# A change to a kernel

A Trainium2 kernel in Tile. Each change is traced through the code before it is run; then its result is given, and at the end why.

## The inputs

From the reference program:

~~~python
kernel_name = 'mk_adaln_ffn_d1_seqx_r2_d1fd78'
~~~

The reference program's inputs, by name, type and shape:

~~~text
x: float32 [8, 512, 1024]
cond_2048: float32 [8, 1024]
L0_cond_Wq: float32 [512, 512]
L0_cond_Wk: float32 [512, 512]
L0_cond_Wv: float32 [512, 512]
L0_cond_b: float32 [1]
L0_ffn_weight: int8 [1024, 1024]
L0_ffn_w_scale: float32 [1024, 1]
L0_ffn_bias: float32 [1024]
~~~

## The kernel

This version passes the check below.

~~~python
import math
from contextlib import ExitStack
import concourse.bass as bass
import concourse.tile as tile
from concourse import mybir
from concourse.masks import make_identity
from concourse._compat import with_exitstack
F32 = mybir.dt.float32
F16 = mybir.dt.float16
BF = mybir.dt.bfloat16
I8 = mybir.dt.int8
I32 = mybir.dt.int32
F32R = mybir.dt.float32r
AF = mybir.ActivationFunctionType
ALU = mybir.AluOpType
AX = mybir.AxisListType
PSUM = bass.MemoryType.PSUM
P = 128
DH = 32
HG = P // DH
HALF = 512
NEG = 1e30
HIGH = 3.0e38
ROUND = 12582912.0
EPS = 1e-7
@with_exitstack
def kernel_body(
    ctx: ExitStack,
    tc: tile.TileContext,
    x: bass.AP,
    cond: bass.AP,
    condT: bass.AP,
    wqT: bass.AP,
    wkT: bass.AP,
    wvT: bass.AP,
    att_b: bass.AP,
    w8T: bass.AP,
    w_scale: bass.AP,
    bias: bass.AP,
    out: bass.AP,
):
    nc = tc.nc
    B, C, T = x.shape
    N = out.shape[2]
    NG = C // P
    NT = T // P
    NH = T // HALF
    HN = HALF // P
    n_groups = B * NG
    n_halves = n_groups * NH
    n_steps = n_halves * NT
    SG = NH * NT
    UH = HG * HN
    NOT_SUMMED = 2
    SCALE = 1.0 / math.sqrt(DH)
    const = ctx.enter_context(tc.tile_pool(name="const", bufs=1))
    xpool = ctx.enter_context(tc.tile_pool(name="x", bufs=5))
    mpool = ctx.enter_context(tc.tile_pool(name="mask", bufs=2))
    qkpool = ctx.enter_context(tc.tile_pool(name="qk", bufs=2))
    stack = ctx.enter_context(tc.tile_pool(name="stack", bufs=4))
    epool = ctx.enter_context(tc.tile_pool(name="e", bufs=3))
    small = ctx.enter_context(tc.tile_pool(name="small", bufs=2))
    work = ctx.enter_context(tc.tile_pool(name="work", bufs=1))
    ps_s = ctx.enter_context(tc.tile_pool(name="ps_s", bufs=2, space=PSUM))
    ps_m = ctx.enter_context(tc.tile_pool(name="ps_m", bufs=1, space=PSUM))
    ps_av = ctx.enter_context(tc.tile_pool(name="ps_av", bufs=1, space=PSUM))
    ps_job = ctx.enter_context(tc.tile_pool(name="ps_job", bufs=1, space=PSUM))
    early = ["projections"]
    def bank(name, dtype=F32, shape=(P, HALF)):
        if early[0] == "projections":
            return ps_s.tile(list(shape), dtype, tag="s", name=name)
        return ps_job.tile(list(shape), dtype, tag="job", name=name)
    x_sb = {}
    def load_x(b, c):
        x_sb[b, c] = xpool.tile([P, T], F32, tag="x", name=f"x_{b}_{c}")
        nc.sync.dma_start(x_sb[b, c], x[b, c * P : (c + 1) * P, :])
    w_qk = {}
    def load_w(i, which):
        cols = slice(i % NG * P, (i % NG + 1) * P)
        name, src = (("wq", wqT), ("wk", wkT))[which]
        w = const.tile([P, NG, P], F32, tag=name, name=f"{name}_{i}")
        nc.sync.dma_start(w, src[:, cols].rearrange("(c p) o -> p c o", p=P))
        w_qk[i, which] = w
    wv_sb = const.tile([P, NG, C], F32, tag="wv", name="wv")
    load_w(0, 0)
    load_x(0, 0)
    load_x(0, 1)
    nb = const.tile([P, 1], F32, tag="nb", name="nb")
    nc.sync.dma_start(nb, att_b[0].partition_broadcast(P))
    cT = const.tile([P, B, NT], F32, tag="cT", name="cT")
    nc.sync.dma_start(cT, condT)
    nc.vector.tensor_scalar(nb, nb, NEG, None, ALU.add)
    ident = const.tile([P, P], BF, tag="ident", name="ident")
    make_identity(nc, ident)
    ones_b = const.tile([P, P], BF, tag="ones_b", name="ones_b")
    nc.gpsimd.memset(ones_b, 1.0)
    ones_f = const.tile([P, DH], F32, tag="ones_f", name="ones_f")
    nc.gpsimd.memset(ones_f, 1.0)
    rounding = const.tile([P, 2], F32, tag="rounding", name="rounding")
    nc.gpsimd.memset(rounding[:, 0:1], ROUND)
    nc.gpsimd.memset(rounding[:, 1:2], -ROUND)
    parts = []
    for a in range(2):
        part = const.tile([P, HN, HG, DH], BF, tag=f"part{a}", name=f"part{a}")
        nc.gpsimd.memset(part, 0.0)
        parts.append(part)
    w8_sb = const.tile([P, NT, N], BF, tag="w8", name="w8_sb")
    ws_sb = const.tile([P, N], F32, tag="ws", name="ws_sb")
    bias_sb = const.tile([P, N], F32, tag="bias", name="bias_sb")
    def load_ffn():
        nc.sync.dma_start(ws_sb, w_scale[0].partition_broadcast(P))
        nc.sync.dma_start(bias_sb, bias[0].partition_broadcast(P))
        for k in range(NT):
            w8 = work.tile([P, N // 4], I32, tag=("o", "o16")[k % 2], name=f"w8raw_{k}")
            nc.sync.dma_start(w8, w8T[k * P : (k + 1) * P, :])
            nc.gpsimd.tensor_copy(w8_sb[:, k, :], w8.bitcast(I8))
    masks = {}
    def load_mask(b):
        raw = work.tile([P, T], F32, tag="xr", name=f"mask_{b}")
        nc.sync.dma_start(raw, cond[b].partition_broadcast(P))
        masks[b] = raw
    def prepare_mask(b, step):
        if step == 0:
            raw = masks[b]
            top = mpool.tile([P, 1], F32, tag="top", name=f"top_{b}")
            nc.vector.tensor_reduce(top, raw, AX.X, ALU.max)
            less = mpool.tile([P, 1], F32, tag="less", name=f"less_{b}")
            nc.vector.tensor_scalar(less, top, -1.0, None, ALU.mult)
            kbias = mpool.tile([P, NT], F32, tag="kbias", name=f"kbias_{b}")
            nc.vector.tensor_scalar(kbias, cT[:, b, :], top, nb, ALU.subtract, ALU.mult)
            row = mpool.tile([P, T], BF, tag="row", name=f"row_{b}")
            masks[b] = row, top, kbias, raw, less
        elif step == 1:
            _, _, _, raw, less = masks[b]
            nc.scalar.activation(raw, raw, AF.Identity, bias=less)
        else:
            row, _, _, raw, _ = masks[b]
            nc.scalar.activation(row, raw, AF.Copy, scale=nb)
    full = {}
    splits = {}
    def project(i, which, h, part):
        b, g = divmod(i, NG)
        name = "qk"[which]
        w = w_qk[i, which]
        cols = slice(h * HALF, (h + 1) * HALF)
        if part == 0:
            jobs[name] = bank(f"{name}ps_{i}_{h}")
        acc = jobs[name]
        for c in range(part * NG // 2, (part + 1) * NG // 2):
            nc.tensor.matmul(acc, w[:, c, :], x_sb[b, c][:, cols], start=(c == 0), stop=(c == NG - 1))
        if part == 0:
            return
        if h == 0:
            high = work.tile([P, T], F32R, tag=f"{name}h", name=f"{name}h_{i}")
            low = work.tile([P, T], F32R, tag=f"{name}l", name=f"{name}l_{i}")
            splits[i, which] = high, low
        high, low = splits[i, which]
        f = qkpool.tile([P, HALF], F32, tag=f"{name}{h}", name=f"{name}f_{i}_{h}")
        full[i, which, h] = f
        top = masks[b][1]
        for dst in (high[:, cols], f):
            if which == 0:
                nc.scalar.activation(dst, acc, AF.Copy, scale=top)
            else:
                nc.scalar.copy(dst, acc)
        def rest():
            if which == 0:
                nc.vector.scalar_tensor_tensor(
                    low[:, cols], acc, top, high[:, cols].bitcast(F32), ALU.mult, ALU.subtract
                )
            else:
                nc.vector.tensor_tensor(
                    low[:, cols], acc, high[:, cols].bitcast(F32), ALU.subtract
                )
        later.append(rest)
    v_sb = {}
    def project_v(i, h, part):
        b, g = divmod(i, NG)
        HK = NT // 2
        if part == 0:
            jobs["v"] = bank(f"vps_{i}_{h}", shape=(P, HK, P))
        if h == 0 and part == 0:
            v_sb[i] = work.tile([P, NT, P], F32, tag="v", name=f"v_{i}", bufs=2)
        acc = jobs["v"]
        for t in range(part * HK // 2, (part + 1) * HK // 2):
            k = h * HK + t
            for c in range(NG):
                nc.tensor.matmul(
                    acc[:, t, :],
                    x_sb[b, c][:, k * P : (k + 1) * P],
                    wv_sb[:, c, g * P : (g + 1) * P],
                    start=(c == 0),
                    stop=(c == NG - 1),
                )
        if part == 1:
            nc.scalar.copy(v_sb[i][:, h * HK : (h + 1) * HK, :], acc)
    stacks = {}
    def stack_head(i, j, which):
        order = ((0, 0, 1, 1), (0, 1, 0, 1))[which]
        high_low = splits[i, which]
        s = stack.tile([P, T], F32R, tag="qk"[which], name=f"{'qk'[which]}s_{i}_{j}")
        for a, part in enumerate(order):
            nc.sync.dma_start(
                s[a * DH : (a + 1) * DH, :].bitcast(F32),
                high_low[part][j * DH : (j + 1) * DH, :].bitcast(F32),
            )
        stacks[i, j, which] = s
    tops = {}
    def maxima(k):
        X, u = divmod(k, UH)
        i, h = divmod(X, NH)
        j, n = divmod(u, HN)
        q, kk = stacks[i, j, 0], stacks[i, j, 1]
        row = masks[i // NG][0]
        if u == 0:
            tops[X] = small.tile([P, HN, HG], F32, tag="tops", name=f"tops_{X}")
        pool, tag = (ps_s, "s") if early[0] and k % 3 else (ps_m, "m")
        acc = pool.tile([P, NH, HALF], F32, tag=tag, name=f"mps_{k}")
        n0 = h * HN + n
        for a in range(NH):
            nc.tensor.matmul(
                acc[:, a, :],
                q[:, n0 * P : (n0 + 1) * P],
                kk[:, a * HALF : (a + 1) * HALF],
                start=True,
                stop=True,
            )
        rest = work.tile([P, T], BF, tag="rest", name=f"rest_{k}")
        nc.vector.tensor_tensor_reduce(
            out=rest,
            in0=acc.rearrange("p h t -> p (h t)"),
            in1=row,
            scale=-1.0,
            scalar=HIGH,
            op0=ALU.add,
            op1=ALU.min,
            accum_out=tops[X][:, n, j : j + 1],
        )
    shifts = {}
    def split_tops(X):
        left = tops.pop(X)
        part = parts[X % 2]
        for s in range(3):
            piece = part[:, :, :, s]
            nc.gpsimd.tensor_copy(piece, left)
            if s < 2:
                nc.gpsimd.tensor_tensor(left, left, piece, ALU.subtract)
    def place_tops(X):
        tr = bank(f"trps_{X}", BF, (P, HN, P))
        for n in range(HN):
            nc.tensor.transpose(tr[:, n, :], parts[X % 2][:, n].rearrange("p j r -> p (j r)"), ident)
        shifts[X] = small.tile([P, HN, P], BF, tag="shift", name=f"shift_{X}")
        nc.vector.tensor_copy(shifts[X], tr)
    exps = {}
    sums = {}
    def scores(s):
        X, kc = divmod(s, NT)
        i, h = divmod(X, NH)
        kbias = masks[i // NG][2]
        q = full[i, 0, h]
        kh, k0 = divmod(kc, HN)
        k = full[i, 1, kh]
        shift = shifts[X].rearrange("p n t -> p (n t)")
        accs = [ps_s.tile([P, 2, HALF], F32, tag="s", name=f"sps_{s}_{a}") for a in range(2)]
        for j in range(HG):
            r = slice(j * DH, (j + 1) * DH)
            nc.tensor.matmul(
                accs[j // 2][:, j % 2, :], ones_b[r, :], shift[r, :], start=True, stop=False
            )
        for j in range(HG):
            r = slice(j * DH, (j + 1) * DH)
            nc.tensor.matmul(
                accs[j // 2][:, j % 2, :],
                k[r, k0 * P : (k0 + 1) * P],
                q[r, :],
                start=False,
                stop=True,
            )
        e = epool.tile([P, HG, HALF], F32, tag="e", name=f"e_{s}")
        for a, acc in enumerate(accs):
            nc.scalar.activation(
                e[:, 2 * a : 2 * a + 2, :], acc, AF.Exp, bias=kbias[:, kc : kc + 1], scale=SCALE
            )
        exps[s] = e
    def add_up(s):
        X, kc = divmod(s, NT)
        if kc == 0 or s >= n_steps - NOT_SUMMED:
            return
        if kc == 1:
            sums[X] = work.tile([P, HG, HALF], F32, tag="sum", name=f"sum_{X}", bufs=2)
        other = exps[s - 1] if kc == 1 else sums[X]
        pieces = HG if s % SG in (10, 15) else 1
        for a in range(pieces):
            js = slice(a * HG // pieces, (a + 1) * HG // pieces)
            nc.gpsimd.tensor_tensor(sums[X][:, js, :], other[:, js, :], exps[s][:, js, :], ALU.add)
    accs_av = {}
    ys = {}
    def product(s):
        X, kc = divmod(s, NT)
        i, h = divmod(X, NH)
        if kc == 0:
            accs_av[X] = ps_av.tile([P, HALF], F32, tag="av", name=f"av_{X}")
        for j in range(HG):
            r = slice(j * DH, (j + 1) * DH)
            nc.tensor.matmul(
                accs_av[X][r, :],
                v_sb[i][:, kc, r],
                exps[s][:, j, :],
                start=(kc == 0),
                stop=(kc == NT - 1),
            )
        if kc == NT - 1:
            if h == 0:
                ys[i] = work.tile([P, T], F32, tag="y", name=f"y_{i}", bufs=2)
            nc.scalar.copy(ys[i][:, h * HALF : (h + 1) * HALF], accs_av.pop(X))
    dens = {}
    def denominators(X):
        acc = bank(f"dps_{X}")
        terms = [sums.pop(X)]
        if X == n_halves - 1:
            terms += [exps[s] for s in range(n_steps - NOT_SUMMED, n_steps)]
        for a, term in enumerate(terms):
            for j in range(HG):
                nc.tensor.matmul(
                    acc[j * DH : (j + 1) * DH, :],
                    ones_f,
                    term[:, j, :],
                    start=(a == 0),
                    stop=(a == len(terms) - 1),
                )
        dens[X] = work.tile([P, HALF], F32, tag="den", name=f"den_{X}")
        nc.vector.tensor_copy(dens[X], acc)
    def normalise(X, step):
        i, h = divmod(X, NH)
        d = dens[X]
        if step < HN:
            piece = d[:, step * P : (step + 1) * P]
            nc.vector.reciprocal(piece, piece)
        else:
            y = ys[i][:, h * HALF : (h + 1) * HALF]
            nc.vector.tensor_tensor(y, y, d, ALU.mult)
    quants = {}
    def quantise(i, step):
        y = ys[i]
        if step == 0:
            scale = small.tile([P, 1], F32, tag="scale", name=f"scale_{i}")
            nc.vector.tensor_reduce(scale, y, AX.X, ALU.max, apply_absolute_value=True)
            nc.vector.tensor_scalar(scale, scale, EPS, 1.0 / 127.0, ALU.max, ALU.mult)
            inv = small.tile([P, 1], F32, tag="inv", name=f"inv_{i}")
            nc.vector.reciprocal(inv, scale)
            quants[i] = inv, scale
        elif step == 1:
            nc.scalar.activation(y, y, AF.Identity, bias=rounding[:, 0:1], scale=quants[i][0])
        else:
            qt = work.tile([P, T], BF, tag="qt", name=f"qt_{i}")
            nc.scalar.activation(qt, y, AF.Identity, bias=rounding[:, 1:2])
            del ys[i]
            quants[i] = qt, quants[i][1]
    outs = {}
    def turn(i):
        qt, scale = quants.pop(i)
        tr = bank(f"qtps_{i}", BF, (P, NT, P))
        for k in range(NT):
            nc.tensor.transpose(tr[:, k, :], qt[:, k * P : (k + 1) * P], ident)
        qT = work.tile([P, NT, P], BF, tag="qT", name=f"qT_{i}")
        later.append(
            lambda: nc.vector.tensor_scalar(qT, tr, -128.0, 127.0, ALU.max, ALU.min)
        )
        outs[i] = qT, scale
    def linear(i, h):
        b, g = divmod(i, NG)
        if h == 0:
            xr = work.tile([P, T], F32, tag="xr", name=f"xr_{i}")
            nc.sync.dma_start(xr, x[b, g * P : (g + 1) * P, :])
            o = work.tile([P, N], F32, tag="o", name=f"o_{i}")
            o16 = work.tile([P, N], F16, tag="o16", name=f"o16_{i}")
            outs[i] += xr, o, o16
        qT, scale, xr, o, o16 = outs[i]
        cols = slice(h * HALF, (h + 1) * HALF)
        acc = bank(f"fps_{i}_{h}")
        for k in range(NT):
            nc.tensor.matmul(acc, qT[:, k, :], w8_sb[:, k, cols], start=(k == 0), stop=(k == NT - 1))
        def rest():
            nc.vector.scalar_tensor_tensor(
                o[:, cols], acc, scale, ws_sb[:, cols], ALU.mult, ALU.mult
            )
        def finish():
            nc.gpsimd.tensor_tensor(o16[:, cols], o[:, cols], bias_sb[:, cols], ALU.add)
            nc.gpsimd.tensor_tensor(o[:, cols], o16[:, cols], xr[:, cols], ALU.add)
            if h == NH - 1:
                nc.sync.dma_start(out[b, g * P : (g + 1) * P, :], o)
                del outs[i]
        later.append(rest)
        next_step.append(finish)
    ctx.enter_context(
        tc.manual_schedule(
            engines={
                mybir.EngineType.PE,
                mybir.EngineType.DVE,
                mybir.EngineType.Activation,
                mybir.EngineType.Pool,
            }
        )
    )
    jobs = {}
    later = []
    next_step = []
    def flush(items):
        while items:
            items.pop(0)()
    LEAD = 1
    Q0 = 13 - 2 * SG
    def group(i):
        return 0 <= i < n_groups
    def half(X):
        return 0 <= X < n_halves
    def before_units(i, slot):
        if slot == 6 and group(i - 1):
            denominators(2 * i - 1)
        if slot == 12 and group(i):
            denominators(2 * i)
        if slot in (7, 15):
            X = 2 * i + (1 if slot == 7 else 2)
            if half(X):
                place_tops(X)
    def between_units(i, slot):
        if slot in (13, 14) and group(i + 2):
            project(i + 2, 0, 0, slot - 13)
        if slot in (0, 1) and group(i + 1):
            project(i + 1, 0, 1, slot)
        if 2 <= slot < 6 and group(i + 1):
            h, part = divmod(slot - 2, 2)
            project(i + 1, 1, h, part)
        if 8 <= slot < 12 and group(i + 1):
            h, part = divmod(slot - 8, 2)
            project_v(i + 1, h, part)
        if slot == 15 and group(i - 1):
            turn(i - 1)
        if slot in (6, 12) and group(i - 2):
            linear(i - 2, slot // 12)
    def after_units(i, slot):
        if 6 <= slot <= 10 and group(i - 1):
            normalise(2 * i - 1, slot - 6)
        if slot >= 12 and group(i):
            normalise(2 * i, slot - 12)
        if slot == 0 and group(i - 1):
            normalise(2 * i - 2, 4)
        if 11 <= slot <= 13 and group(i - 1):
            quantise(i - 1, slot - 11)
        if group(i + 1):
            b, g = divmod(i + 1, NG)
            if slot in (1, 2, 4, 6):
                stack_head(i + 1, (slot + 1) // 2 if slot > 1 else 0, 0)
            if slot in (5, 6):
                stack_head(i + 1, slot - 5, 1)
                if slot == 6:
                    stack_head(i + 1, 2, 1)
                    stack_head(i + 1, 3, 1)
            if slot in (2, 6) and group(i + 2):
                load_w(i + 2, slot // 6)
            if g == NG - 2 and slot == 13 and b + 1 < B:
                load_mask(b + 1)
            if g == NG - 1 and b + 1 < B:
                if slot < 3:
                    prepare_mask(b + 1, slot)
                if slot == 7:
                    load_x(b + 1, 0)
                if slot == 11:
                    for c in range(1, NG):
                        load_x(b + 1, c)
    load_mask(0)
    load_x(0, 2)
    load_x(0, 3)
    load_w(0, 1)
    for step in range(3):
        prepare_mask(0, step)
    for s in range(Q0, n_steps):
        i, slot = divmod(s, SG)
        if s == -NT - LEAD:
            early[0] = "maxima"
        if s == 0:
            early[0] = None
        if s >= 0:
            scores(s)
        k = 2 * (s + NT + LEAD)
        units = 0 <= k < n_halves * UH
        late = s % NT == NT - 1
        if late and units:
            maxima(k)
        if s >= 1:
            product(s - 1)
        if late and half((s + 1) // NT):
            split_tops((s + 1) // NT)
        flush(next_step)
        if late and s >= 1:
            add_up(s - 1)
        if s >= 0 and s % NT != NT - 2:
            add_up(s)
        before_units(i, slot)
        if units and not late:
            maxima(k)
        between_units(i, slot)
        if units:
            maxima(k + 1)
        flush(later)
        after_units(i, slot)
        if s == 8 - SG:
            load_ffn()
        if s == 3 - SG:
            nc.sync.dma_start(wv_sb, wvT.rearrange("(c p) o -> p c o", p=P))
    last = n_groups - 1
    product(n_steps - 1)
    normalise(2 * last, 4)
    denominators(2 * last + 1)
    for step in range(5):
        normalise(2 * last + 1, step)
    linear(last - 1, 0)
    quantise(last, 0)
    flush(later)
    linear(last - 1, 1)
    for step in range(1, 3):
        quantise(last, step)
    flush(later)
    flush(next_step)
    turn(last)
    flush(later)
    for h in range(NH):
        linear(last, h)
        flush(later)
        flush(next_step)
def kernel(
    x,
    cond_2048,
    L0_cond_Wq,
    L0_cond_Wk,
    L0_cond_Wv,
    L0_cond_b,
    L0_ffn_weight,
    L0_ffn_w_scale,
    L0_ffn_bias,
):
    import numpy as np
    import concourse.bacc as bacc
    from concourse.bass_utils import run_bass_kernel_spmd as run
    x = np.asarray(x)
    cond = np.asarray(cond_2048)
    B, C, T = x.shape
    n_out = np.asarray(L0_ffn_weight).shape[0]
    ins = {
        "x": x,
        "cond": cond,
        "condT": cond.reshape(B, T // P, P).transpose(2, 0, 1),
        "wqT": np.asarray(L0_cond_Wq).T,
        "wkT": np.asarray(L0_cond_Wk).T,
        "wvT": np.asarray(L0_cond_Wv).T,
        "att_b": np.asarray(L0_cond_b).reshape(1, 1),
        "w8T": np.ascontiguousarray(np.asarray(L0_ffn_weight).T).view(np.int32),
        "w_scale": np.asarray(L0_ffn_w_scale).reshape(1, n_out),
        "bias": np.asarray(L0_ffn_bias).reshape(1, n_out),
    }
    nc = bacc.Bacc("TRN2", target_bir_lowering=False, num_devices=1)
    arrays, args = {}, []
    for name, a in ins.items():
        a = np.ascontiguousarray(a)
        arrays[f"in_{name}"] = a
        args.append(
            nc.dram_tensor(
                f"in_{name}", a.shape, mybir.dt.from_np(a.dtype), kind="ExternalInput"
            ).ap()
        )
    args.append(nc.dram_tensor("out_0", (B, C, n_out), F32, kind="ExternalOutput").ap())
    with tile.TileContext(nc) as tc:
        kernel_body(tc, *args)
    r = run(nc, [arrays], core_ids=[0])
    return r.results[0]["out_0"]
~~~

## The check

Each version is built for the chip and then run in the instruction-level simulator with its race detector on. The run must end, and the outputs must be finite and agree with the reference within bounds. A version can fail by a data race, a semaphore race, a deadlock, NaN or inf, wrong values, a read of memory that it has not written, or a refusal by the build. The simulator fills memory that was never written with NaN and refuses most reads of bytes that still belong to an earlier tile. Tile gives a tile its slot at its first write; tiles of one tag take their slots in the order in which the code first writes them, while other ready work may be reordered; a deadlock over slots is found when the kernel is built.

## Change 1, to the kernel above

~~~diff
--- before.py
+++ after.py
@@ -51,7 +51,7 @@
     n_steps = n_halves * NT
     SG = NH * NT
     UH = HG * HN
-    NOT_SUMMED = 2
+    last = n_groups - 1
     SCALE = 1.0 / math.sqrt(DH)
     const = ctx.enter_context(tc.tile_pool(name="const", bufs=1))
     xpool = ctx.enter_context(tc.tile_pool(name="x", bufs=5))
@@ -65,10 +65,8 @@
     ps_m = ctx.enter_context(tc.tile_pool(name="ps_m", bufs=1, space=PSUM))
     ps_av = ctx.enter_context(tc.tile_pool(name="ps_av", bufs=1, space=PSUM))
     ps_job = ctx.enter_context(tc.tile_pool(name="ps_job", bufs=1, space=PSUM))
-    early = ["projections"]
+    early = [True]
     def bank(name, dtype=F32, shape=(P, HALF)):
-        if early[0] == "projections":
-            return ps_s.tile(list(shape), dtype, tag="s", name=name)
         return ps_job.tile(list(shape), dtype, tag="job", name=name)
     x_sb = {}
     def load_x(b, c):
@@ -82,9 +80,12 @@
         nc.sync.dma_start(w, src[:, cols].rearrange("(c p) o -> p c o", p=P))
         w_qk[i, which] = w
     wv_sb = const.tile([P, NG, C], F32, tag="wv", name="wv")
-    load_w(0, 0)
+    load_w(0, 1)
     load_x(0, 0)
     load_x(0, 1)
+    load_w(0, 0)
+    load_x(0, 2)
+    load_x(0, 3)
     nb = const.tile([P, 1], F32, tag="nb", name="nb")
     nc.sync.dma_start(nb, att_b[0].partition_broadcast(P))
     cT = const.tile([P, B, NT], F32, tag="cT", name="cT")
@@ -127,15 +128,16 @@
             less = mpool.tile([P, 1], F32, tag="less", name=f"less_{b}")
             nc.vector.tensor_scalar(less, top, -1.0, None, ALU.mult)
             kbias = mpool.tile([P, NT], F32, tag="kbias", name=f"kbias_{b}")
-            nc.vector.tensor_scalar(kbias, cT[:, b, :], top, nb, ALU.subtract, ALU.mult)
             row = mpool.tile([P, T], BF, tag="row", name=f"row_{b}")
             masks[b] = row, top, kbias, raw, less
         elif step == 1:
-            _, _, _, raw, less = masks[b]
+            _, _, kbias, raw, less = masks[b]
             nc.scalar.activation(raw, raw, AF.Identity, bias=less)
+            nc.scalar.activation(kbias, cT[:, b, :], AF.Identity, bias=less)
         else:
-            row, _, _, raw, _ = masks[b]
+            row, _, kbias, raw, _ = masks[b]
             nc.scalar.activation(row, raw, AF.Copy, scale=nb)
+            nc.scalar.activation(kbias, kbias, AF.Copy, scale=nb)
     full = {}
     splits = {}
     def project(i, which, h, part):
@@ -173,6 +175,41 @@
                     low[:, cols], acc, high[:, cols].bitcast(F32), ALU.subtract
                 )
         later.append(rest)
+    def first_projections():
+        pair = ps_s.tile([P, NH, HALF], F32, tag="s", name="kps_0")
+        accs = [(1, 0, pair[:, 0, :]), (1, 1, pair[:, 1, :]), (0, 0, bank("qps_0"))]
+        for c in range(NG):
+            for which, h, acc in accs:
+                nc.tensor.matmul(
+                    acc,
+                    w_qk[0, which][:, c, :],
+                    x_sb[0, c][:, h * HALF : (h + 1) * HALF],
+                    start=(c == 0),
+                    stop=(c == NG - 1),
+                )
+        top = masks[0][1]
+        for which in (1, 0):
+            name = "qk"[which]
+            high = work.tile([P, T], F32R, tag=f"{name}h", name=f"{name}h_0")
+            low = work.tile([P, T], F32R, tag=f"{name}l", name=f"{name}l_0")
+            splits[0, which] = high, low
+        for which, h, acc in accs:
+            name = "qk"[which]
+            f = qkpool.tile([P, HALF], F32, tag=f"{name}{h}", name=f"{name}f_0_{h}")
+            full[0, which, h] = f
+            if which == 0:
+                nc.scalar.activation(f, acc, AF.Copy, scale=top)
+            elif h == 0:
+                nc.vector.tensor_copy(f, acc)
+            else:
+                nc.scalar.copy(f, acc)
+        for which, h, acc in accs:
+            cols = slice(h * HALF, (h + 1) * HALF)
+            high, low = splits[0, which]
+            nc.scalar.copy(high[:, cols], full[0, which, h])
+            nc.gpsimd.tensor_tensor(
+                low[:, cols], full[0, which, h], high[:, cols].bitcast(F32), ALU.subtract
+            )
     v_sb = {}
     def project_v(i, h, part):
         b, g = divmod(i, NG)
@@ -195,27 +232,33 @@
         if part == 1:
             nc.scalar.copy(v_sb[i][:, h * HK : (h + 1) * HK, :], acc)
     stacks = {}
+    def stack_tile(i, j, which):
+        stacks[i, j, which] = stack.tile(
+            [P, T], F32R, tag="qk"[which], name=f"{'qk'[which]}s_{i}_{j}"
+        )
     def stack_head(i, j, which):
         order = ((0, 0, 1, 1), (0, 1, 0, 1))[which]
         high_low = splits[i, which]
-        s = stack.tile([P, T], F32R, tag="qk"[which], name=f"{'qk'[which]}s_{i}_{j}")
+        if (i, j, which) not in stacks:
+            stack_tile(i, j, which)
+        s = stacks[i, j, which]
         for a, part in enumerate(order):
             nc.sync.dma_start(
                 s[a * DH : (a + 1) * DH, :].bitcast(F32),
                 high_low[part][j * DH : (j + 1) * DH, :].bitcast(F32),
             )
-        stacks[i, j, which] = s
     tops = {}
+    def maxima_bank(k):
+        pool, tag = (ps_s, "s") if early[0] and k % 3 else (ps_m, "m")
+        return pool.tile([P, NH, HALF], F32, tag=tag, name=f"mps_{k}")
     def maxima(k):
         X, u = divmod(k, UH)
         i, h = divmod(X, NH)
         j, n = divmod(u, HN)
         q, kk = stacks[i, j, 0], stacks[i, j, 1]
-        row = masks[i // NG][0]
         if u == 0:
             tops[X] = small.tile([P, HN, HG], F32, tag="tops", name=f"tops_{X}")
-        pool, tag = (ps_s, "s") if early[0] and k % 3 else (ps_m, "m")
-        acc = pool.tile([P, NH, HALF], F32, tag=tag, name=f"mps_{k}")
+        acc = maxima_bank(k)
         n0 = h * HN + n
         for a in range(NH):
             nc.tensor.matmul(
@@ -225,6 +268,26 @@
                 start=True,
                 stop=True,
             )
+        take_maxima(k, acc, X, j, n)
+    def first_maxima(k):
+        if k == 0:
+            tops[0] = small.tile([P, HN, HG], F32, tag="tops", name="tops_0")
+        n = k // 2
+        accs = [maxima_bank(k + j) for j in range(2)]
+        for a in range(NH):
+            for j in range(2):
+                r = slice(j * DH, (j + 1) * DH)
+                nc.tensor.matmul(
+                    accs[j][:, a, :],
+                    full[0, 0, 0][r, n * P : (n + 1) * P],
+                    full[0, 1, a][r, :],
+                    start=True,
+                    stop=True,
+                )
+        for j in range(2):
+            take_maxima(k + j, accs[j], 0, j, n)
+    def take_maxima(k, acc, X, j, n):
+        row = masks[X // NH // NG][0]
         rest = work.tile([P, T], BF, tag="rest", name=f"rest_{k}")
         nc.vector.tensor_tensor_reduce(
             out=rest,
@@ -284,15 +347,12 @@
         exps[s] = e
     def add_up(s):
         X, kc = divmod(s, NT)
-        if kc == 0 or s >= n_steps - NOT_SUMMED:
+        if kc == 0 or X == n_halves - 1:
             return
         if kc == 1:
             sums[X] = work.tile([P, HG, HALF], F32, tag="sum", name=f"sum_{X}", bufs=2)
         other = exps[s - 1] if kc == 1 else sums[X]
-        pieces = HG if s % SG in (10, 15) else 1
-        for a in range(pieces):
-            js = slice(a * HG // pieces, (a + 1) * HG // pieces)
-            nc.gpsimd.tensor_tensor(sums[X][:, js, :], other[:, js, :], exps[s][:, js, :], ALU.add)
+        nc.gpsimd.tensor_tensor(sums[X], other, exps[s], ALU.add)
     accs_av = {}
     ys = {}
     def product(s):
@@ -314,22 +374,26 @@
                 ys[i] = work.tile([P, T], F32, tag="y", name=f"y_{i}", bufs=2)
             nc.scalar.copy(ys[i][:, h * HALF : (h + 1) * HALF], accs_av.pop(X))
     dens = {}
+    def add_rows(acc, term, start, stop):
+        for j in range(HG):
+            nc.tensor.matmul(
+                acc[j * DH : (j + 1) * DH, :], ones_f, term[:, j, :], start=start, stop=stop
+            )
+    def take_denominators(X, acc):
+        dens[X] = work.tile([P, HALF], F32, tag="den", name=f"den_{X}")
+        nc.vector.tensor_copy(dens[X], acc)
     def denominators(X):
         acc = bank(f"dps_{X}")
-        terms = [sums.pop(X)]
-        if X == n_halves - 1:
-            terms += [exps[s] for s in range(n_steps - NOT_SUMMED, n_steps)]
-        for a, term in enumerate(terms):
-            for j in range(HG):
-                nc.tensor.matmul(
-                    acc[j * DH : (j + 1) * DH, :],
-                    ones_f,
-                    term[:, j, :],
-                    start=(a == 0),
-                    stop=(a == len(terms) - 1),
-                )
-        dens[X] = work.tile([P, HALF], F32, tag="den", name=f"den_{X}")
-        nc.vector.tensor_copy(dens[X], acc)
+        add_rows(acc, sums.pop(X), True, True)
+        take_denominators(X, acc)
+    last_sum = []
+    def last_denominators(s):
+        kc = s % NT
+        if kc == 0:
+            last_sum.append(ps_m.tile([P, HALF], F32, tag="m", name="dps_last"))
+        add_rows(last_sum[0], exps[s], kc == 0, kc == NT - 1)
+        if kc == NT - 1:
+            take_denominators(n_halves - 1, last_sum[0])
     def normalise(X, step):
         i, h = divmod(X, NH)
         d = dens[X]
@@ -340,32 +404,42 @@
             y = ys[i][:, h * HALF : (h + 1) * HALF]
             nc.vector.tensor_tensor(y, y, d, ALU.mult)
     quants = {}
+    def largest(i, h=None):
+        y = ys[i] if h is None else ys[i][:, h * HALF : (h + 1) * HALF]
+        top = small.tile([P, 1], F32, tag=f"top{h or 0}", name=f"ytop_{i}_{h or 0}")
+        nc.vector.tensor_reduce(top, y, AX.X, ALU.max, apply_absolute_value=True)
+        return top
+    def find_scale(i, top):
+        scale = small.tile([P, 1], F32, tag="scale", name=f"scale_{i}")
+        nc.vector.tensor_scalar(scale, top, EPS, 1.0 / 127.0, ALU.max, ALU.mult)
+        inv = small.tile([P, 1], F32, tag="inv", name=f"inv_{i}")
+        nc.vector.reciprocal(inv, scale)
+        qt = work.tile([P, T], BF, tag="qt", name=f"qt_{i}")
+        quants[i] = inv, scale, qt
+    def round_y(i, step, cols=slice(0, T)):
+        inv, _, qt = quants[i]
+        y = ys[i][:, cols]
+        if step == 0:
+            nc.scalar.activation(y, y, AF.Identity, bias=rounding[:, 0:1], scale=inv)
+        else:
+            nc.scalar.activation(qt[:, cols], y, AF.Identity, bias=rounding[:, 1:2])
     def quantise(i, step):
-        y = ys[i]
         if step == 0:
-            scale = small.tile([P, 1], F32, tag="scale", name=f"scale_{i}")
-            nc.vector.tensor_reduce(scale, y, AX.X, ALU.max, apply_absolute_value=True)
-            nc.vector.tensor_scalar(scale, scale, EPS, 1.0 / 127.0, ALU.max, ALU.mult)
-            inv = small.tile([P, 1], F32, tag="inv", name=f"inv_{i}")
-            nc.vector.reciprocal(inv, scale)
-            quants[i] = inv, scale
-        elif step == 1:
-            nc.scalar.activation(y, y, AF.Identity, bias=rounding[:, 0:1], scale=quants[i][0])
+            find_scale(i, largest(i))
         else:
-            qt = work.tile([P, T], BF, tag="qt", name=f"qt_{i}")
-            nc.scalar.activation(qt, y, AF.Identity, bias=rounding[:, 1:2])
-            del ys[i]
-            quants[i] = qt, quants[i][1]
+            round_y(i, step - 1)
     outs = {}
-    def turn(i):
-        qt, scale = quants.pop(i)
+    def turn(i, pieces=1):
+        _, scale, qt = quants.pop(i)
         tr = bank(f"qtps_{i}", BF, (P, NT, P))
-        for k in range(NT):
-            nc.tensor.transpose(tr[:, k, :], qt[:, k * P : (k + 1) * P], ident)
         qT = work.tile([P, NT, P], BF, tag="qT", name=f"qT_{i}")
-        later.append(
-            lambda: nc.vector.tensor_scalar(qT, tr, -128.0, 127.0, ALU.max, ALU.min)
-        )
+        def rest(ks):
+            nc.vector.tensor_scalar(qT[:, ks, :], tr[:, ks, :], -128.0, 127.0, ALU.max, ALU.min)
+        for a in range(pieces):
+            ks = slice(a * NT // pieces, (a + 1) * NT // pieces)
+            for k in range(ks.start, ks.stop):
+                nc.tensor.transpose(tr[:, k, :], qt[:, k * P : (k + 1) * P], ident)
+            later.append(lambda ks=ks: rest(ks))
         outs[i] = qT, scale
     def linear(i, h):
         b, g = divmod(i, NG)
@@ -385,13 +459,15 @@
                 o[:, cols], acc, scale, ws_sb[:, cols], ALU.mult, ALU.mult
             )
         def finish():
-            nc.gpsimd.tensor_tensor(o16[:, cols], o[:, cols], bias_sb[:, cols], ALU.add)
-            nc.gpsimd.tensor_tensor(o[:, cols], o16[:, cols], xr[:, cols], ALU.add)
-            if h == NH - 1:
+            engine = nc.vector if i == last else nc.gpsimd
+            engine.tensor_tensor(o16[:, cols], o[:, cols], bias_sb[:, cols], ALU.add)
+            engine.tensor_tensor(o[:, cols], o16[:, cols], xr[:, cols], ALU.add)
+            if i == last:
+                nc.sync.dma_start(out[b, g * P : (g + 1) * P, cols], o[:, cols])
+            elif h == NH - 1:
                 nc.sync.dma_start(out[b, g * P : (g + 1) * P, :], o)
-                del outs[i]
         later.append(rest)
-        next_step.append(finish)
+        finishes.append(finish)
     ctx.enter_context(
         tc.manual_schedule(
             engines={
@@ -404,20 +480,21 @@
     )
     jobs = {}
     later = []
-    next_step = []
+    finishes = []
     def flush(items):
         while items:
             items.pop(0)()
     LEAD = 1
-    Q0 = 13 - 2 * SG
+    FIRST = -NT - LEAD
+    FIRST_ROWS = 4
     def group(i):
         return 0 <= i < n_groups
     def half(X):
         return 0 <= X < n_halves
     def before_units(i, slot):
-        if slot == 6 and group(i - 1):
+        if slot == 3 and group(i - 1):
             denominators(2 * i - 1)
-        if slot == 12 and group(i):
+        if slot == 11 and group(i):
             denominators(2 * i)
         if slot in (7, 15):
             X = 2 * i + (1 if slot == 7 else 2)
@@ -431,24 +508,48 @@
         if 2 <= slot < 6 and group(i + 1):
             h, part = divmod(slot - 2, 2)
             project(i + 1, 1, h, part)
-        if 8 <= slot < 12 and group(i + 1):
+        if i < 0:
+            if slot in (7, 8):
+                project(0, 0, 1, slot - 7)
+            if 9 <= slot < 13:
+                h, part = divmod(slot - 9, 2)
+                project_v(0, h, part)
+        elif 8 <= slot < 12 and group(i + 1):
             h, part = divmod(slot - 8, 2)
             project_v(i + 1, h, part)
-        if slot == 15 and group(i - 1):
-            turn(i - 1)
-        if slot in (6, 12) and group(i - 2):
-            linear(i - 2, slot // 12)
+        slots = (2, 4) if i == last else (6, 12)
+        if slot in slots and group(i - 2):
+            linear(i - 2, slots.index(slot))
+        if i == last:
+            if slot == 12:
+                turn(i - 1)
+            if slot in (13, 14):
+                linear(i - 1, slot - 13)
     def after_units(i, slot):
-        if 6 <= slot <= 10 and group(i - 1):
-            normalise(2 * i - 1, slot - 6)
-        if slot >= 12 and group(i):
-            normalise(2 * i, slot - 12)
-        if slot == 0 and group(i - 1):
-            normalise(2 * i - 2, 4)
-        if 11 <= slot <= 13 and group(i - 1):
-            quantise(i - 1, slot - 11)
-        if group(i + 1):
-            b, g = divmod(i + 1, NG)
+        if slot in (3, 4, 5, 7) and group(i - 1):
+            normalise(2 * i - 1, (3, 4, 5, 7).index(slot))
+        if slot == 8 and group(i - 1):
+            normalise(2 * i - 1, 4)
+        if slot in (11, 12, 13) and group(i):
+            normalise(2 * i, slot - 11)
+        if i == last:
+            if slot in (14, 15):
+                normalise(2 * i, slot - 11)
+        else:
+            if slot == 15 and group(i):
+                normalise(2 * i, 3)
+            if slot == 0 and group(i - 1):
+                normalise(2 * i - 2, 4)
+        if 9 <= slot <= 11 and group(i - 1):
+            quantise(i - 1, slot - 9)
+        if i < 0 and slot == 8:
+            for j in range(HG):
+                stack_tile(0, j, 0)
+                stack_tile(0, j, 1)
+            for j in (2, 3, 0, 1):
+                stack_head(0, j, 1)
+                stack_head(0, j, 0)
+        if group(i + 1) and i >= 0:
             if slot in (1, 2, 4, 6):
                 stack_head(i + 1, (slot + 1) // 2 if slot > 1 else 0, 0)
             if slot in (5, 6):
@@ -456,8 +557,10 @@
                 if slot == 6:
                     stack_head(i + 1, 2, 1)
                     stack_head(i + 1, 3, 1)
-            if slot in (2, 6) and group(i + 2):
-                load_w(i + 2, slot // 6)
+        if group(i + 1):
+            b, g = divmod(i + 1, NG)
+            if group(i + 2) and (slot in (2, 6) if i >= 0 else slot in (9, 10)):
+                load_w(i + 2, slot // 6 if i >= 0 else slot - 9)
             if g == NG - 2 and slot == 13 and b + 1 < B:
                 load_mask(b + 1)
             if g == NG - 1 and b + 1 < B:
@@ -469,65 +572,66 @@
                     for c in range(1, NG):
                         load_x(b + 1, c)
     load_mask(0)
-    load_x(0, 2)
-    load_x(0, 3)
-    load_w(0, 1)
+    nc.sync.dma_start(wv_sb, wvT.rearrange("(c p) o -> p c o", p=P))
     for step in range(3):
         prepare_mask(0, step)
-    for s in range(Q0, n_steps):
+    first_projections()
+    for s in range(FIRST, n_steps):
         i, slot = divmod(s, SG)
-        if s == -NT - LEAD:
-            early[0] = "maxima"
         if s == 0:
-            early[0] = None
+            early[0] = False
         if s >= 0:
             scores(s)
-        k = 2 * (s + NT + LEAD)
-        units = 0 <= k < n_halves * UH
-        late = s % NT == NT - 1
+        k = 2 * (s - FIRST)
+        units = k < n_halves * UH
+        rows = s < FIRST + FIRST_ROWS
+        late = s % NT == NT - 1 and s >= -1
         if late and units:
             maxima(k)
         if s >= 1:
             product(s - 1)
+            if s > n_steps - NT:
+                last_denominators(s - 1)
         if late and half((s + 1) // NT):
             split_tops((s + 1) // NT)
-        flush(next_step)
+        if slot in (10, 13) or i == last:
+            flush(finishes)
         if late and s >= 1:
             add_up(s - 1)
         if s >= 0 and s % NT != NT - 2:
             add_up(s)
         before_units(i, slot)
-        if units and not late:
+        if rows:
+            first_maxima(k)
+        elif units and not late:
             maxima(k)
         between_units(i, slot)
-        if units:
+        if units and not rows:
             maxima(k + 1)
+        if slot == 15 and group(i - 1) and i < last:
+            turn(i - 1)
         flush(later)
         after_units(i, slot)
-        if s == 8 - SG:
+        if s == FIRST + 3:
             load_ffn()
-        if s == 3 - SG:
-            nc.sync.dma_start(wv_sb, wvT.rearrange("(c p) o -> p c o", p=P))
-    last = n_groups - 1
     product(n_steps - 1)
-    normalise(2 * last, 4)
-    denominators(2 * last + 1)
+    last_denominators(n_steps - 1)
+    tops_y = [largest(last, 0)]
+    flush(finishes)
     for step in range(5):
         normalise(2 * last + 1, step)
-    linear(last - 1, 0)
-    quantise(last, 0)
-    flush(later)
-    linear(last - 1, 1)
-    for step in range(1, 3):
-        quantise(last, step)
-    flush(later)
-    flush(next_step)
-    turn(last)
+    tops_y.append(largest(last, 1))
+    nc.vector.tensor_tensor(tops_y[0], tops_y[0], tops_y[1], ALU.max)
+    find_scale(last, tops_y[0])
+    for h in range(NH):
+        for step in range(2):
+            round_y(last, step, slice(h * HALF, (h + 1) * HALF))
+    turn(last, NH)
     flush(later)
     for h in range(NH):
         linear(last, h)
         flush(later)
-        flush(next_step)
+        flush(finishes)
 def kernel(
     x,
     cond_2048,
~~~

### Trace

1. The hunks in order:
 - Setup: `last` replaces `NOT_SUMMED`. `bank` always returns `ps_job`, tag "job".
 - Input DMAs are reordered.
 - `kbias` moves from DVE to two ACT instructions.
 - New `first_projections`: one "s" pair, one "job" bank, and tags kh, kl, qh, ql.
 - `stack_tile` is split from `stack_head`. `first_maxima` and `take_maxima` are added, reading `full` directly.
 - `add_up` skips the last half. `last_denominators` uses tag "m".
 - `quantise` is split up, with new small tags top0 and top1. `turn` can work in pieces.
 - `finish` runs on DVE for the last group and stores half by half.
 - Loop: it starts at `FIRST`. Denominators move from slots 6 and 12 to 3 and 11. Normalise, quantise, linear and turn slots move too.
 - Tail rewritten.

2. Constants. `load_x(0, 3)` and the 512-column halves fit C=512 and T=1024, so NG=4, NT=8, NH=2, HN=4, SG=16, UH=16. `FIRST` = -9, and `divmod(-9, 16)` gives i=-1, slot 7. PSUM: ps_s takes 2×2 banks, ps_m 2, ps_av 1, ps_job 1, which is 8 in all. The PSUM pools do not grow.

3. Does `kbias` have its inputs? It was (cT-top)*nb. Now `bias=less` adds -top and `scale=nb` multiplies by nb. `less` is written in step 0, before both instructions. The value is the same.

4. `first_projections`: three accumulation groups are interleaved over c. Could one group's start clear another's bits? `pair[:, 0, :]` and `pair[:, 1, :]` are separate 2 KiB banks and "qps_0" is a third. The Trainium skill's PSUM page confines the clear to one bank, so the groups are independent. Operands: GpSimd reads only `full` and `high`, both SBUF. Both halves of kh and kl are written here, and half 0 of qh and ql. Half 1 comes from `project(0, 0, 1, ...)` in slots 7 and 8, which finds `splits[0, 0]` already set.

5. `first_maxima` for k = 0, 2, 4, 6: n = 0, 1, 2, 3 with heads 0 and 1, so eight of the sixteen units of half 0. `maxima(8)` then has u=8, j=2. Banks: k=0 is "m", 1 "s", 2 "s", 3 "m", 4 and 5 "s", 6 "m", 7 "s". Two row tiles, partitions 0-31 and 32-63, always write separate PSUM tiles. At k=4 both tiles are "s", which has two slots. That closes it.

6. Stacks at i=-1, slot 8: is q's half 1 there? `project(0, 0, 1, 1)` runs in slot 8, then `flush(later)` writes `low`, then `after_units` starts the DMAs. `maxima(8)` comes at s=-5 (slot 11), after them. First writes go in the order 2, 3, 0, 1 over four empty slots. Later stack tiles at i=0 wait on maxima of s=0 to 6, while their first reader is `maxima(32)` at s=7. No cycle follows even if slots rotate by first write.

7. Weights: `load_w(1, 0)` in slot 9 follows the last read of wq_0 in slot 8. `load_w(1, 1)` in slot 10 follows `first_projections`. `project(1, 0, 0, 0)` in slot 13 finds wq_1. Clean.

8. The "job" bank at i=-1: q in slots 7-8, v in slots 9-10 and 11-12, q of group 1 in slots 13-14, `place_tops(0)` in slot 15. `before_units` needs `group(-1)` for a denominator in slot 11, which is false. Each tile is finished before the next begins.

9. The "job" bank at i=0. `project_v(1, h, part)` takes slots 8 to 11: slot 8 is h=0 part 0, slot 9 h=0 part 1, slot 10 h=1 part 0, slot 11 h=1 part 1. The tile vps_1_1 is first written in slot 10 by `jobs["v"] = bank(...)` and its matmuls for t = 0, 1. It gets t = 2, 3 and its reader, `nc.scalar.copy(v_sb[i][:, h * HK : (h + 1) * HK, :], acc)`, only in slot 11's `between_units`.

10. What else takes that bank in slot 11? `if slot == 11 and group(i): denominators(2 * i)` stands in `before_units`, which the loop calls ahead of `between_units`. So dps_0 is asked for with `acc = bank(f"dps_{X}")` while vps_1_1 still has half its matmuls to come. Does another slot exist? `ps_job = ctx.enter_context(tc.tile_pool(name="ps_job", bufs=1, space=PSUM))` gives one slot, and `bank` has no other branch.

11. Could PE run the projection matmuls first and free the bank? The kernel enters `tc.manual_schedule` with PE, DVE, Activation and Pool named, so PE follows written order: the `add_rows` matmuls, then `maxima(k)`, then project_v part 1. The first `add_rows` matmul needs vps_1_1 released. The release needs the slot-11 matmuls and the ACT copy, and those matmuls stand behind it on PE. That is a closed cycle. Reordering of other ready work would not help either if tag "job" keeps its first-write order on an ordered PE.

12. Did the former slots meet this? Denominators stood in slot 12, after v's slot 11 and before q's slot 13, and in slot 6, after k's slot 5. Both were gaps. The new slot 3 has the same trouble: `project(i + 1, 1, 0, 0)` opens kps in slot 2 and closes it in slot 3 after `before_units`, so for i from 1 to n_groups-2 `denominators(2 * i - 1)` waits on an open tile. Slot 11 at i=0 comes first.

13. Remaining places.
 - The sum for X=2i is finished by slot 7, so slot 11 has its data; only the bank is missing.
 - `last_denominators` takes "m" from s = n_steps-7, after the last maxima at n_steps-10, so that tag is free. It holds products kc=0 to 7 in order.
 - The tail's `largest(last, 0)` reads a half normalised by slot 15, and half 1 follows its five normalise steps.
 - `turn(last, NH)` writes one bank in two pieces with reads appended to `later`, after all transposes. Operands are legal.

14. Forecast: nothing found before i=0, slot 11 fails. There, on the fixed PE order, the denominators wait for the single "job" slot whose holder is completed only by later PE matmuls. This holds for every input and should be found as a slot deadlock at build. The one doubt is whether manual scheduling really keeps PE in written order.

Verdict before the run: it deadlocks (chance of passing: 9 in 100).

### Result

The version deadlocked.

~~~text
DeadlockException: Deadlock detected!
Tile xr_0_1920 (needed by I-1921, InstDMACopy from kernel.py::448) is waiting for a slot of tag 'xr' of pool 'work' (bufs=1); all of that tag's slots are held by mask_1_1565.
Tile x_1_1_2178 (needed by I-2179, InstDMACopy from kernel.py::74) is waiting for a slot of tag 'x' of pool 'x' (bufs=5); all of that tag's slots are held by x_0_0_94, x_0_1_96, x_0_2_100, x_0_3_102, x_1_0_2004.
Tile wq_3_1119 (needed by I-1120, InstDMACopy from kernel.py::80) is waiting for a slot of tag 'wq' of pool 'const' (bufs=1); all of that tag's slots are held by wq_2_507.
Tile wk_3_1289 (needed by I-1290, InstDMACopy from kernel.py::80) is waiting for a slot of tag 'wk' of pool 'const' (bufs=1); all of that tag's slots are held by wk_2_667.
Tile dps_0_844 (needed by I-845, InstMatmult from kernel.py::379) is waiting for a slot of tag 'job' of pool 'ps_job' (bufs=1); all of that tag's slots are held by vps_1_1_812.
If the tiles on a line above must be live at the same time, raise bufs= for their tag or give some of them another tag.
  line 676, in kernel: with tile.TileContext(nc) as tc:
~~~

## Trying a fix

Steps 10 to 12 found it: dps_0_844, at line 379, awaits vps_1_1_812. Calling denominators after `flush(later)` cures slots 3 and 11 without moving either. Separately, the `i == last` branch loses slot 0's `normalise(2 * i - 2, 4)`; that call moves out of `else`.

~~~diff
--- before.py
+++ after.py
@@ -493,8 +493,4 @@
         return 0 <= X < n_halves
     def before_units(i, slot):
-        if slot == 3 and group(i - 1):
-            denominators(2 * i - 1)
-        if slot == 11 and group(i):
-            denominators(2 * i)
         if slot in (7, 15):
             X = 2 * i + (1 if slot == 7 else 2)
@@ -527,4 +523,8 @@
                 linear(i - 1, slot - 13)
     def after_units(i, slot):
+        if slot == 3 and group(i - 1):
+            denominators(2 * i - 1)
+        if slot == 11 and group(i):
+            denominators(2 * i)
         if slot in (3, 4, 5, 7) and group(i - 1):
             normalise(2 * i - 1, (3, 4, 5, 7).index(slot))
@@ -539,6 +539,6 @@
             if slot == 15 and group(i):
                 normalise(2 * i, 3)
-            if slot == 0 and group(i - 1):
-                normalise(2 * i - 2, 4)
+        if slot == 0 and group(i - 1):
+            normalise(2 * i - 2, 4)
         if 9 <= slot <= 11 and group(i - 1):
             quantise(i - 1, slot - 9)
~~~

In slots 3 and 11 the projection matmuls, ACT copies and deferred DVE reader now all precede the denominators, so the "job" bank can be released. The den tile is still written before normalise step 0 in the same slot. Slots 4 and 12 open the next bank afterwards. No tile or bank is added. The remaining risk is a later fault, in the last group or tail, that the deadlock hid. Chance of passing: 86 in 100.

The patched version passed the check.

The run confirms that the slot cycle is gone and that the outputs agree; the patched version was not run on a chip. The patch cures the fault for the check. It gives up the denominators' place ahead of the slot's maxima on PE. By the code, slots 2 and 10, before the two-part tiles open, are another place. Slot 12 opens a "job" tile only from i = 2 on; for i = 0 and 1 the next one after the denominators comes in slot 13. The `normalise` hunk was not tested alone, so the run does not prove it was needed.

## Why change 1 failed

The deciding rule: a `bufs=1` slot passes on only after its holder's last access, and PE, named in `tc.manual_schedule`, keeps written order. The code gives the count and the order; the message confirms the count, the tile that holds the slot and the tile that waits. The old slots 6 and 12 lay in gaps between two-part tiles and protected the earlier kernel.

By the code there was a second fault: a branch on the group in which a deferred step runs must not skip a step that the group before it still owes. The last `normalise` step of group `last - 1`'s half 0 falls in slot 0 of i = `last`, where the `else` was not taken. That half would have stayed undivided. No run showed this.

On a chip. The build stops while the instructions are being ordered, so no program exists and nothing reaches a chip.

The trace in hindsight. The cause of the deadlock is the one that the trace reached, and steps 9 to 11 hold. The result settles the doubt in step 14, whether manual scheduling keeps PE in written order.

The slot 3 case of step 12 was not shown by itself, because the build stopped first. The patched version avoids it in the same way as slot 11, by asking after `flush(later)`.

The trace named moved `normalise` slots in step 1 but did not follow them across the change from i = `last - 1` to i = `last`, so it missed the skipped multiply. The checks of steps 3 to 8 fit the patched version, which leaves those lines standing, except that the slot 11 call named in step 8 now stands in `after_units` under the same guard.

To carry over. When a change moves a user of a `bufs=1` tag under a manual schedule, list which tile of that tag is open in each slot and compare call order within the slot (`before_units` ahead of `between_units`, `flush(later)` after both). Under such a schedule, a tile of a `bufs=1` tag that is filled in two parts must not be straddled by another request for its tag on the same engine. Where a branch treats the last group apart, also count every step that the group before it still owes.
